# A change to a kernel

A Trainium2 kernel in raw Bass. Each change is traced through the code before it is run; then its result is given, and at the end why.

## The inputs

From the reference program:

~~~python
kernel_name = 'mk_sandwich_d1_jaxref_r2_9a5a61'
~~~

The reference program's inputs, by name, type and shape:

~~~text
L0_attn_x: float32 [2, 4096, 512]
L0_attn_w_qkv: float32 [1536, 512]
L0_attn_w_proj: float32 [512, 512]
L0_attn_b_proj: float32 [512]
L0_ffn_Wq: float32 [512, 512]
L0_ffn_Wk: float32 [512, 512]
L0_ffn_Wv: float32 [512, 512]
L0_ffn_Wqa: float32 [512, 64]
L0_ffn_Wqb: float32 [64, 512]
L0_ffn_Wka: float32 [512, 64]
L0_ffn_Wkb: float32 [64, 512]
L0_ffn_Wg1a: float32 [512, 16]
L0_ffn_Wg1b: float32 [16, 512]
L0_ffn_bg1: float32 [512]
L0_ffn_Wg2a: float32 [512, 16]
L0_ffn_Wg2b: float32 [16, 512]
L0_ffn_bg2: float32 [512]
L0_ffn_We: float32 [512, 4]
L0_ffn_Wga: float32 [512, 64]
L0_ffn_Wgb: float32 [64, 512]
L0_ffn_norm_w: float32 [64]
L0_ffn_Wo: float32 [512, 512]
~~~

## The kernel

This version passes the check below. Parts that the changes do not touch are left out, as marked.

~~~python
import concourse.bass as bass
from concourse import mybir
from contextlib import ExitStack
BATCH, SEQ, C = 2, 4096, 512
P = 128
KT = C // P
TILES = SEQ // P
GT = 4
GROUPS = TILES // GT
H1, D1 = 16, 32
H2, D2 = 8, 64
PAIRS = H2 // 2
NEXP = 4
REGION = 13060
PATHS = 1 + NEXP
LORA, GLR = 64, 16
# ... lines 17 to 21 left out
W_SCALE = 64.0
QZ_SCALE = 64.0
TINY = 1e-30
LS_SCALE = 16.0
# ... lines 26 to 37 left out
L_COLS = 2 * P + NEXP
def sandwich_kernel(nc, x_d, wqkv_d, wproj_d, bproj_d, wb_d, wl_d, ws_d, wo_d, nw_d, consts_d, out_d):
    f32, f16 = mybir.dt.float32, mybir.dt.float16
    ALU = mybir.AluOpType
    ACT = mybir.ActivationFunctionType
    X = mybir.AxisListType.X
# ... lines 44 to 49 left out
    with ExitStack() as ctx:
        def sb(name, *shape, dt=f32):
            return ctx.enter_context(nc.sbuf_tensor(name, [P, *shape], dt))
        wqk = sb("wqk", 2, KT, 2 * C, dt=f16)
        bproj = sb("bproj", C)
        wb = sb("wb", 2, KT, 3 * C, dt=f16)
        wl = sb("wl", 2, KT, L_COLS, dt=f16)
        ws = sb("ws", 2, 5, C, dt=f16)
        wo = sb("wo", 2, KT, C, dt=f16)
# ... lines 59 to 66 left out
        ident, causal, centred, halves = const("ident"), const("causal"), const("centred"), const("halves")
        blocks, score, one_rows = const("blocks"), const("score"), const("one_rows")
        mix = sb("mix", 2, KT, C, dt=f16)
        bias16 = sb("bias16", C, dt=f16)
        rk, ksum_q = sb("rk", KT), sb("ksum_q", KT)
        kden = sb("kden", KT, P)
        region = sb("region", REGION)
        region2 = sb("region2", REGION2)
        cursor = [0, 0]
        def cut(*shape, own=0, dt=f32):
            n = 1
            for k in shape:
                n *= k
            words = n // 2 if dt == f16 else n
            a = (region, region2)[own][:, cursor[own]:cursor[own] + words]
            cursor[own] += words
            if dt == f16:
                a = a.bitcast(f16)
            if len(shape) == 1:
                return a
            names = "abcd"[:len(shape)]
            return a.rearrange(f"p ({' '.join(names)}) -> p {' '.join(names)}", **dict(zip(names, shape)))
# ... lines 89 to 94 left out
        cursor[0] = 0
        moment = cut(KT, C)
        ctxT = cut(KT, P)
        cursor[0] = 2 * GT * C
        w_in = cut(KT, 2 * C)
        cursor[0] = 2 * GT * C
        mix_f = cut(KT, C)
        cursor[0] = 0
        qz, xn = cut(C), cut(2, C, dt=f16)
        xnT, qz16 = cut(2, KT, P, dt=f16), cut(2, KT, P, dt=f16)
# ... lines 105 to 107 left out
        ls16 = gch[:, 0:2 * C].bitcast(f16).rearrange("p (x a b) -> p x a b", x=2, a=2)
        v, vm = cut(2, C), cut(NEXP, C)
        ep1, em1, ep2, em2 = cut(C), cut(C), cut(C), cut(C)
        q1g, k1g, q2g, k2g = ep1, em1, ep2, em2
# ... lines 112 to 123 stand in the diff
        x4 = cut(GT, C, own=1)
        kacc = cut(2, C, own=1)
        assert cursor[1] <= REGION2, cursor
        cursor[1] = 0
# ... lines 128 to 130 left out
        cursor[1] = 0
# ... lines 132 to 134 left out
        decay = sb("decay", PAIRS, PATHS)
        exs = sb("exs", 2, PAIRS, PATHS, 2)
        og, og16, ogT = sb("og", C), sb("og16", 2, C, dt=f16), sb("ogT", 2, KT, P, dt=f16)
        osq = junk = og
# ... lines 139 to 145 stand in the diff
        xmean, wsum = sb("xmean", 1), sb("wsum", KT)
        lnv = sb("lnv", 3, 1)
        rstd = sb("rstd", 3, 1)
        lnv1, rstd1 = sb("lnv1", 1), sb("rstd1", 1)
# ... lines 150 to 156 stand in the diff
        bank = [psum[:, i, :] for i in range(8)]
        bank16 = [x.bitcast(f16) for x in bank]
        sems = {}
        def S(name):
            if name not in sems:
                sems[name] = ctx.enter_context(nc.semaphore(name))
            return sems[name]
        CREDITS = {
            "scalar": ["xT4_full", "kh_ok", "q_read", "xh_ok",
                       "xnT_ok", "low1_ok", "labi_ok", "lexp_ok", "abs_ok", "ex_ok", "ln_ok", "sig_ok",
# ... lines 167 to 178 stand in the diff
                S(name)
        def cur(n):
            return n + 2
        def prev(n):
            return n + 1
# ... lines 184 to 237 left out
        def _(pe):
            mm = nc.tensor.matmul
# ... lines 240 to 242 left out
            def mm3(out, lhs, rhs, start, stop):
# ... lines 244 to 261 stand in the diff
                if again:
# ... lines 263 to 268 left out
            def low_rank(n):
                pe.wait_ge(S("xnT_ok"), cur(n))
                for part in range(2):
                    for g in range(KT):
                        last = mm3(bank[7][:, part * P:(part + 1) * P], lambda x: wl[:, x, g, part * P:(part + 1) * P],
                            lambda x: xnT[:, x, g, :], g == 0, g == KT - 1)
                last.then_inc(S("low_pe"), 1)
# ... lines 276 to 288 stand in the diff
                mm(out, low[:, which, :], ws[:, 0, k, :], start=True, stop=False)
                return mm(out, low[:, which, :], ws[:, 1, k, :], start=False, stop=True)
            def gates(n):
                pe.wait_ge(S("low_ok"), cur(n))
                pe.wait_ge(S("am1_ok"), prev(n))
                pe.wait_ge(S("am2_ok"), prev(n))
                for k, which in ((0, 1), (1, 1), (2, 0)):
                    last = second(bank[4 + k], which, k)
                last.then_inc(S("g_pe"), 1)
            def wide(n, where, w0, done):
                for g in range(KT):
                    last = mm3(bank[where], lambda x: xnT[:, x, g, :], lambda x: wb[:, x, g, w0:w0 + C], g == 0, g == KT - 1)
                last.then_inc(S(done), 1)
# ... lines 302 to 329 stand in the diff
                    f = slice(pr * P, (pr + 1) * P)
                    for x in range(2):
                        mm(bank[1][:, pr * 10:pr * 10 + 2], ls16[:, x, 0, f], halves16[:, :], start=(x == 0), stop=(x == 1))
                    for x in range(2):
                        last = mm(bank[1][:, pr * 10 + 2:pr * 10 + 10], ls16[:, x, 1, f],
                                  hm[:, :, :].rearrange("p e h -> p (e h)"), start=(x == 0), stop=(x == 1))
# ... lines 336 to 348 stand in the diff
                    for odd in range(2):
                        h = slice(odd * D2, odd * D2 + D2)
                        last = mm(bank[where[odd]][:, pr * P:(pr + 1) * P], kT[h, pr, :], qT[h, pr, :], start=True, stop=True)
                last.then_inc(S("a_pe"), 1)
            def state_products(n, p, ahead):
                pe.wait_ge(S("vm_ok"), cur(n))
# ... lines 355 to 360 left out
                pe.wait_ge(S("e2_ok"), cur(n))
                if ahead:
                    pe.wait_ge(S("x1_ok"), cur(n + 1))
# ... lines 364 to 381 stand in the diff
                for pr in range(PAIRS):
                    for odd in range(2):
                        h = 2 * pr + odd
                        last = mm(bank[7][:, h * D2:(h + 1) * D2], am1[:, odd, pr, :], v[:, p, h * D2:(h + 1) * D2],
                                  start=False, stop=True, skip_group_check=True)
                last.then_inc(S("o_pe"), 1)
            def og_transpose(n):
                pe.wait_ge(S("og_ok"), cur(n))
# ... lines 390 to 399 left out
            def step(n, p, front=True, back=True, ahead=True):
                m, mp = n - 1, 1 - p
                if front:
                    low_rank(n)
# ... lines 404 to 425 stand in the diff
                    half_sums(n)
                if ahead:
# ... lines 428 to 436 left out
            with batches(pe) as b:
# ... lines 438 to 499 left out
                for g in range(KT):
# ... lines 501 to 507 stand in the diff
                step(n0, 0, back=False)
# ... lines 509 to 514 left out
        def _(act):
# ... lines 516 to 524 left out
            def rstd_of(n, k, src, eps):
                ac(junk[:, :], src, ACT.Square, accum_out=ss[:, k, :]).then_inc(S(f"ss{k}_ok"), 1)
                act.wait_ge(S(f"ss{k}_ok"), n + 1)
                ac(lnv[:, k, :], ss[:, k, :], ACT.Ln, bias=eps[:, :], scale=1.0 / C).then_inc(S(f"lnv{k}_ok"), 1)
                act.wait_ge(S(f"lnv{k}_ok"), n + 1)
                ac(rstd[:, k, :], lnv[:, k, :], ACT.Exp, scale=-0.5).then_inc(S(f"rstd{k}"), 1)
            def to_cols(n, dst, where, k, done):
                act.wait_ge(S("tr_pe"), n * 4 + 2 + k)
                ac(dst.rearrange("p a b -> p (a b)"), bank[where], ACT.Copy).then_inc(S(done), 1)
            def ahead_centre(n, p):
                act.wait_ge(S(f"xb{p}_in"), loads(n, p))
                ac(junk[:, :], xb[:, p, :], ACT.Copy, scale=1.0 / C, accum_out=xmean[:, :]).then_inc(S("xmean_ok"), 1)
                act.wait_ge(S("xmean_ok"), n + 1)
# ... lines 538 to 544 stand in the diff
                act.wait_ge(S("rstd1"), n + 1)
                act.wait_ge(S("t_pe"), prev(n))
                ac(xn[:, 0], x1[:, p, :], ACT.Copy, scale=rstd[:, 1, :]).then_inc(S("xnh_ok"), 1)
            def ahead_full(n, p):
                act.wait_ge(S("t_pe"), cur(n))
                act.wait_ge(S("q1_pe"), prev(n))
                ac(xnT.rearrange("p x a b -> p (x a b)"), bank16[7], ACT.Copy).then_inc(S("xnT_ok"), 1)
# ... lines 552 to 560 stand in the diff
                up, down = slice(0, LORA), slice(LORA, P)
# ... lines 562 to 564 left out
                ac(low[down, 3, :], parts[down, 1, :], ACT.Copy, scale=LOW_SCALE).then_inc(S("low1_ok"), 1)
            def front_label(n):
                act.wait_ge(S("lab_ok"), n + 1)
                act.wait_ge(S("rx_pe"), prev(n))
                ac(lab_i[:, :], ident16[:, :], ACT.Copy, scale=lab[:, :]).then_inc(S("labi_ok"), 1)
# ... lines 570 to 582 left out
            def front_sig_high(n):
                act.wait_ge(S("ls_ok"), cur(n))
                ac(ls16[:, 0].rearrange("p a b -> p (a b)"), logsig[:, 0:2, :].rearrange("p a b -> p (a b)"), ACT.Copy,
                   scale=LS_SCALE).then_inc(S("lsh_ok"), 1)
            def front_sig(n):
                ac(logsig[:, 2, :], logsig[:, 2, :], ACT.Exp).then_inc(S("sig_ok"), 1)
            def front_v(n, p):
                act.wait_ge(S("v_pe"), cur(n))
                ac(v[:, p, :], bank[1], ACT.Copy, scale=1.0 / W_SCALE).then_inc(S("v_ok"), 1)
            def front_ke(n):
                act.wait_ge(S("kd_ok"), cur(n))
                ac(kd, kd, ACT.Exp).then_inc(S("ke_ok"), 1)
            def front_exps(n):
                act.wait_ge(S("cum1_pe"), cur(n))
                act.wait_ge(S("tr_pe"), n * 4 + 1)
                act.wait_ge(S("u_pe"), prev(n))
# ... lines 599 to 606 stand in the diff
                ac(exs[:, p, :, :, :].rearrange("p a b c -> p (a b c)"), bank[1][:, 0:PAIRS * 10], ACT.Exp,
                   scale=1.0 / LS_SCALE).then_inc(S("exs_ok"), 1)
            def front_transposed(n):
# ... lines 610 to 624 stand in the diff
                act.wait_ge(S("oln_ok"), n + 1)
                ac(ors[:, :], oln[:, :], ACT.Exp, scale=-0.5).then_inc(S("ors_ok"), 1)
            def back_og(n):
                act.wait_ge(S("og_pe"), cur(n))
                act.wait_ge(S("wo_pe"), prev(n))
# ... lines 630 to 633 left out
            def step(n, p, front=True, back=True, ahead=True):
                m = n - 1
                if front:
                    front_low(n)
                    front_v(n, p)
                    front_label(n)
# ... lines 640 to 653 stand in the diff
                if back:
# ... lines 655 to 672 left out
            with batches(act) as b:
# ... lines 674 to 687 left out
                def query(g, m):
# ... lines 689 to 691 left out
                    ac(q4[:, :, m, :], bank[3].rearrange("p (t c) -> p t c", t=GT), ACT.Relu,
                       scale=1.0 / W_SCALE).then_inc(S("q_read"), 1)
# ... lines 694 to 738 left out
                n0 = b * TILES
# ... lines 740 to 755 left out
        def _(pool):
# ... lines 757 to 773 left out
            def row_sums(w, rows):
                half = C // 2
# ... lines 776 to 824 left out
            def add_keys(u):
# ... lines 826 to 839 stand in the diff
                nc.gpsimd.tensor_tensor(am1[:, :, :, :], am1[:, :, :, :], am2[:, :, :, :], ALU.add).then_inc(S("am_ok"), 1)
            def front_vm(n, p):
                pool.wait_ge(S("v_ok"), cur(n))
# ... lines 843 to 849 stand in the diff
                nc.gpsimd.tensor_tensor(kd.rearrange("p (h d) -> p h d", h=H2), kd.rearrange("p (h d) -> p h d", h=H2),
                                        kfac[:, :].unsqueeze(2).to_broadcast([P, H2, D2]), ALU.mult).then_inc(S("kr_ok"), 1)
                pool.wait_ge(S("e2_ok"), cur(n))
                pool.wait_ge(S("kr_ok"), cur(n))
                nc.gpsimd.tensor_tensor(k2g, kd, em2, ALU.mult).then_inc(S("k2g_ok"), 1)
            def front_state(n):
                pool.wait_ge(S("decay_ok"), n + 1)
# ... lines 857 to 872 stand in the diff
                    front_k2(n)
                    front_state(n)
            for b in range(BATCH):
# ... lines 876 to 891 left out
                n0 = b * TILES
# ... lines 893 to 899 left out
        def _(dve):
# ... lines 901 to 921 left out
            def heads(ap):
                return ap.rearrange("p (h d) -> p h d", h=H2)
            def wide(ap, n):
                return ap.unsqueeze(2).to_broadcast([ap.shape[0], ap.shape[1], n])
            def split(n, dst, src, high, done):
                ve.tensor_copy(dst[:, 0], src).then_inc(S(high), 1)
                dve.wait_ge(S(high), n + 1)
                ve.tensor_tensor(dst[:, 1], src, dst[:, 0], ALU.subtract).then_inc(S(done), 1)
            def ahead_residual(n, p, again=True):
                if again:
# ... lines 932 to 938 stand in the diff
            def back_masks(n):
# ... lines 940 to 946 stand in the diff
                dve.wait_ge(S("a_pe"), n * 2 + 3)
                dve.wait_ge(S("am_ok"), prev(n))
# ... lines 949 to 952 left out
            def back_carry1(n):
                dve.wait_ge(S("u_pe"), cur(n))
# ... lines 955 to 969 stand in the diff
                g, g_low, g_copy = slice(ROW_G, ROW_ONE), slice(0, 2 * GLR), slice(2 * GLR, 4 * GLR)
# ... lines 971 to 974 left out
                ve.tensor_scalar(low[g_copy, 1, :], parts[g, 0, :], LOW_SCALE, None, ALU.mult)
# ... lines 976 to 982 stand in the diff
                ve.tensor_scalar(ldiff[:, :], logits, lmax[:, :], None, ALU.subtract).then_inc(S("ldiff_ok"), 1)
# ... lines 984 to 996 stand in the diff
                dve.wait_ge(S("rr_ok"), n + 1)
                ve.tensor_scalar(rq[:, :], rr[:, :], D2 ** -0.5, None, ALU.mult).then_inc(S("rq_ok"), 1)
# ... lines 999 to 1011 stand in the diff
                dve.wait_ge(S("sil_ok"), prev(n))
                ve.scalar_tensor_tensor(flat(logsig), psum[:, 4:7, :].rearrange("p a b -> p (a b)"), 0.0, gch,
                                        ALU.min, ALU.subtract).then_inc(S("ls_ok"), 1)
            def front_sil(n, p):
                dve.wait_ge(S("sig_ok"), cur(n))
                ve.tensor_tensor(sil[:, p, :], bank[6], logsig[:, 2, :], ALU.mult).then_inc(S("sil_ok"), 1)
            def front_lslow(n):
                dve.wait_ge(S("lsh_ok"), n + 1)
                ve.scalar_tensor_tensor(flat(ls16[:, 1]), flat(logsig[:, 0:2, :]), LS_SCALE, flat(ls16[:, 0]),
# ... lines 1021 to 1032 stand in the diff
                dve.wait_ge(S("ksum_ok"), n + 1)
                ve.reciprocal(krec[:, :], ksum[:, :]).then_inc(S("krec_ok"), 1)
                dve.wait_ge(S("krec_ok"), n + 1)
                ve.tensor_scalar(kfac[:, :], krec[:, :], rr[:, :], None, ALU.mult).then_inc(S("kfac_ok"), 1)
            def front_gated_1(n):
# ... lines 1038 to 1044 stand in the diff
                dve.wait_ge(S("rq_ok"), n + 1)
                ve.scalar_tensor_tensor(q2g, bank[4], rq[:, :], ep2, ALU.mult, ALU.mult).then_inc(S("q2g_ok"), 1)
            def front_decay(n, p):
                dve.wait_ge(S("exs_ok"), cur(n))
                dve.wait_ge(S("state_ok"), prev(n))
                ve.tensor_tensor(decay[:, :, :], exs[:, 1 - p, :, :, 1], exs[:, p, :, :, 0], ALU.mult).then_inc(S("decay_ok"), 1)
            def ahead_qz(n, p):
# ... lines 1052 to 1058 stand in the diff
                dve.wait_ge(S("y_pe"), prev(n))
                split(n, qz16.rearrange("p x a b -> p x (a b)"), qz[:, :], "qzh_ok", "qz_ok")
            def back_norm(n):
                dve.wait_ge(S("osq_ok"), cur(n))
# ... lines 1063 to 1069 stand in the diff
            def back_split(n):
                dve.wait_ge(S("ogf_ok"), n + 1)
                dve.wait_ge(S("og_pe"), prev(n))
                split(n, og16[:, :, :], og[:, :], "ogh_ok", "og_ok")
            def back_out(n, p):
# ... lines 1075 to 1077 left out
                ve.scalar_tensor_tensor(ob[:, p, :], bank[7], rstd[:, 2, :], x1[:, p, :], ALU.mult, ALU.add).then_inc(S("out_ok"), 1)
            def step(n, p, front=True, back=True, ahead=True):
                m, mp = n - 1, 1 - p
# ... lines 1081 to 1087 left out
                    front_label(n)
# ... lines 1089 to 1103 stand in the diff
                    back_gated(m, mp)
# ... lines 1105 to 1121 left out
            with batches(dve) as b:
# ... lines 1123 to 1173 left out
                dve.wait_ge(S("ctx_pe"), b * 2 + 2)
# ... lines 1175 to 1182 stand in the diff
                n0 = b * TILES
                dve.wait_ge(S("mix_ok"), b * 2 + 1)
                ve.scalar_tensor_tensor(flat(mix[:, 1]), flat(mix_f), W_SCALE, flat(mix[:, 0]), ALU.mult, ALU.subtract).then_inc(S("mix_ok"), 1)
# ... lines 1186 to 1196 left out
def layouts(i):
    import numpy as np
    def tiles(w):
        return np.ascontiguousarray(w.reshape(w.shape[0] // P, P, w.shape[1]).transpose(1, 0, 2))
    a = {k: np.asarray(v) for k, v in i.items()}
    low = np.zeros((C, L_COLS), np.float32)
    low[:, 0:LORA] = a["L0_ffn_Wga"]
    low[:, ROW_G:ROW_G + GLR] = a["L0_ffn_Wg1a"]
    low[:, ROW_G + GLR:ROW_ONE] = a["L0_ffn_Wg2a"]
    low[:, P:P + LORA] = a["L0_ffn_Wqa"]
    low[:, P + LORA:2 * P] = a["L0_ffn_Wka"]
    low[:, 2 * P:] = a["L0_ffn_We"]
    second = np.zeros((P, 5, C), np.float32)
    for gate, (w, bias) in enumerate((("L0_ffn_Wg1b", "L0_ffn_bg1"), ("L0_ffn_Wg2b", "L0_ffn_bg2"))):
        for rows in range(0, ROW_ONE, 2 * GLR):
            second[rows + gate * GLR:rows + gate * GLR + GLR, gate] = a[w]
        second[ROW_ONE:ROW_ONE + 2, gate] = a[bias]
    for k, w in ((2, "L0_ffn_Wgb"), (3, "L0_ffn_Wqb"), (4, "L0_ffn_Wkb")):
        second[0:LORA, k] = second[LORA:, k] = a[w]
    cst = np.zeros((P, N_CONSTS), np.float32)
    s, t = np.arange(P)[:, None], np.arange(P)[None, :]
    def put(name, value):
        lo, hi = CONSTS[name]
# ... lines 1220 to 1230 left out
    return {
        "x": np.ascontiguousarray(a["L0_attn_x"].reshape(BATCH * SEQ, C)),
        "wqkv": tiles(a["L0_attn_w_qkv"].T),
        "wproj": tiles(a["L0_attn_w_proj"].T),
        "bproj": np.ascontiguousarray(np.broadcast_to(a["L0_attn_b_proj"][None], (P, C))),
        "wb": tiles(np.concatenate([a["L0_ffn_Wq"], a["L0_ffn_Wk"], a["L0_ffn_Wv"]], 1)),
        "wl": tiles(low),
        "ws": second,
        "wo": tiles(a["L0_ffn_Wo"]),
        "nw": np.ascontiguousarray(np.tile(a["L0_ffn_norm_w"], 2)[:, None]),
        "consts": cst,
    }
def kernel(**inputs):
    import numpy as np
# ... lines 1245 to 1253 left out
~~~

## The check

Each version is built for the chip and then run in the instruction-level simulator with its race detector on. The run must end, and the outputs must be finite and agree with the reference within bounds. A version can fail by a data race, a semaphore race, a deadlock, NaN or inf, wrong values, a read of memory that it has not written, or a refusal by the build. The simulator fills memory that was never written with NaN and refuses most reads of bytes that still belong to an earlier tile. The race detector takes semaphore waits and drains, with what follows from them, as order. Queue order serves between TensorE's matmuls and transposes, except in the row-tile case below; on another engine it does not order a compute instruction's write after an earlier compute instruction's read, whatever the distance. It also counts as data races, when nothing orders them, two engines on one PSUM bank and 32-partition quadrant, reads included; two matmuls from different row tiles of one tiling mode into one bank and quadrant; and two Pool instructions in which different Q7 cores both read or both write the same 16 partitions, the cores being counted from each operand's start partition. A wait on an engine's compute instruction covers its earlier compute instructions. Most reads of SBUF or PSUM bytes last written under another tensor's name are refused, padding included.

## Change 1, to the kernel above

~~~diff
--- before.py
+++ after.py
@@ -112,12 +112,13 @@
         kd = cut(C)
         q1T, k1T, q2T, k2T = cut(PAIRS, P), cut(PAIRS, P), cut(PAIRS, P), cut(PAIRS, P)
         assert cursor[0] <= REGION, cursor
-        qm = cut(NEXP, PAIRS, P, own=1)
         am1, am2 = cut(2, PAIRS, P, own=1), cut(2, PAIRS, P, own=1)
-        state = cut(PAIRS, PATHS, P, own=1)
-        carry = cut(PAIRS, PATHS, D2, own=1)
         sil, x1 = cut(2, C, own=1), cut(2, C, own=1)
-        loaded_at = cursor[1]
+        state0, statex = cut(PAIRS, P, own=1), cut(PAIRS, NEXP * D2, own=1)
+        carry0, carryx = cut(PAIRS, P, own=1), cut(PAIRS, NEXP * D2, own=1)
+        osum = cut(C, own=1)
+        loaded_at = max(cursor[1], KT * 3 * C + KT * L_COLS + 5 * C)
+        cursor[1] = loaded_at
         xb, qb, ob = cut(2, C, own=1), cut(2, KT, P, own=1), cut(2, C, own=1)
         assert cursor[1] <= REGION2, cursor
         cursor[1] = loaded_at
@@ -139,7 +140,6 @@
         same_c, same_d = sb("same_c", P), sb("same_d", P, dt=f16)
         ones16 = sb("ones16", P, dt=f16)
         centred16, halves16 = sb("centred16", P, dt=f16), sb("halves16", 2, dt=f16)
-        mb = sb("mb", NEXP, P)
         lab_i = sb("lab_i", P, dt=f16)
         eps_z, eps_y = sb("eps_z", 1), sb("eps_y", 1)
         ss = sb("ss", 3, 1)
@@ -150,7 +150,7 @@
         st1, mv1 = sb("st1", 6), sb("mv1", 2)
         ones = sb("ones", 1)
         lmax, ldiff, lexp, lsum, rr, rq = sb("lmax", 1), sb("ldiff", 4), sb("lexp", 4), sb("lsum", 1), sb("rr", 1), sb("rq", 1)
-        lscore, lab, m4, hm = sb("lscore", 4), sb("lab", 1), sb("m4", 4), sb("hm", NEXP, 2, dt=f16)
+        lscore, lab, m4, hm = sb("lscore", 4), sb("lab", 1), sb("m4", 2, 4), sb("hm", NEXP, 2, dt=f16)
         kmax, ksum, krec, kfac = sb("kmax", H2), sb("ksum", H2), sb("krec", H2), sb("kfac", H2)
         oms, oln, ors = sb("oms", H2), sb("oln", H2), sb("ors", H2)
         psum = ctx.enter_context(nc.psum_tensor("psum", [P, 8, 512], f32))
@@ -167,12 +167,12 @@
                        "v_ok", "ke_ok", "e1_ok", "e2_ok", "exs_ok", "q1T_ok", "k1T_ok", "q2T_ok", "k2T_ok",
                        "osq_ok", "ogT_ok", "z_ok", "xc_ok", "xnh_ok", "x1m_ok"],
             "vector": ["xn8_ok", "xf_ok", "kl_ok", "low_ok", "x1_ok", "xn_ok", "am1_ok", "am2_ok", "carry1_ok", "carry_ok", "ldiff_ok",
-                       "same_ok", "mb_ok", "ls_ok", "lsl_ok", "sil_ok", "kd_ok", "k1g_ok", "q1g_ok", "q2g_ok",
+                       "same_ok", "osum_ok", "ls_ok", "lsl_ok", "sil_ok", "kd_ok", "k1g_ok", "q1g_ok", "q2g_ok",
                        "qz_ok", "on_ok", "og_ok", "out_ok", "hm_ok"],
             "tensor": ["xT4_pe", "q_pe", "k_pe", "moment_pe", "y_pe", "tr_pe", "a_pe", "t_pe", "u_pe", "low_pe",
-                       "inter_pe", "rx_pe", "route_pe", "g_pe", "o_pe", "k2_pe", "q1_pe", "q2_pe", "cum1_pe", "cum_pe", "sum_pe",
+                       "ia_pe", "ib_pe", "inter_pe", "rx_pe", "route_pe", "g_pe", "o_pe", "k2_pe", "q1_pe", "q2_pe", "cum1_pe", "cum_pe", "sum_pe",
                        "den_pe", "og_pe", "wo_pe", "v_pe"],
-            "gpsimd": ["kacc_ok", "qm_ok", "am_ok", "vm_ok", "kr_ok", "k2g_ok", "state_ok"],
+            "gpsimd": ["kacc_ok", "am_ok", "vm_ok", "kr_ok", "k2g_ok", "state_ok"],
         }
         for names in CREDITS.values():
             for name in names:
@@ -244,18 +244,20 @@
                 mm(out, lhs(0), rhs(0), start=start, stop=False)
                 mm(out, lhs(0), rhs(1), start=False, stop=False)
                 return mm(out, lhs(1), rhs(0), start=False, stop=stop)
-            def den(n, p, ahead=True):
+            def den(n, p, ahead=True, back=True):
                 pe.wait_ge(S(f"qb{p}_in"), loads(n, p))
+                if back:
+                    pe.wait_ge(S("sel_ok"), (n - 2) * 8 + 8)
                 if ahead:
                     pe.wait_ge(S("carry_ok"), n)
                 for g in range(KT):
-                    last = mm(bank[3][:, g * P:(g + 1) * P], kden[:, g, :], qb[:, p, g, :], start=True, stop=True)
+                    last = mm(bank[0][:, g * P:(g + 1) * P], kden[:, g, :], qb[:, p, g, :], start=True, stop=True)
                 last.then_inc(S("den_pe"), 1)
             def y_mm(n):
                 pe.wait_ge(S("qz_ok"), cur(n))
-                mm(bank[3], ones16[:, :], bias16[:, :], start=True, stop=False)
+                mm(bank[0], ones16[:, :], bias16[:, :], start=True, stop=False)
                 for g in range(KT):
-                    last = mm3(bank[3], lambda x: qz16[:, x, g, :], lambda x: mix[:, x, g, :], False, g == KT - 1)
+                    last = mm3(bank[0], lambda x: qz16[:, x, g, :], lambda x: mix[:, x, g, :], False, g == KT - 1)
                 last.then_inc(S("y_pe"), 1)
             def xn_transpose(n, again=True):
                 pe.wait_ge(S("xn_ok"), cur(n))
@@ -276,13 +278,13 @@
             def route(n):
                 pe.wait_ge(S("am1_ok"), prev(n))
                 for g in range(KT):
-                    last = mm3(bank[0][:, P:P + NEXP], lambda x: xnT[:, x, g, :], lambda x: wl[:, x, g, 2 * P:],
+                    last = mm3(bank[2][:, 0:NEXP], lambda x: xnT[:, x, g, :], lambda x: wl[:, x, g, 2 * P:],
                                g == 0, g == KT - 1)
                 last.then_inc(S("route_pe"), 1)
             def label_bc(n):
                 pe.wait_ge(S("labi_ok"), cur(n))
-                pe.wait_ge(S("ldiff_ok"), cur(n))
-                mm(bank[0][:, 0:P], ones16[:, :], lab_i[:, :], start=True, stop=True).then_inc(S("rx_pe"), 1)
+                pe.wait_ge(S("low_ok"), cur(n))
+                mm(bank[7][:, 2 * P:3 * P], ones16[:, :], lab_i[:, :], start=True, stop=True).then_inc(S("rx_pe"), 1)
             def second(out, which, k):
                 if which == 1:
                     return mm(out, low[:, 1, :], ws[:, 0, k, :], start=True, stop=True)
@@ -302,28 +304,35 @@
             def project_v(n):
                 pe.wait_ge(S("carry1_ok"), prev(n))
                 wide(n, 1, 2 * C, "v_pe")
-            def project_k2(n):
-                pe.wait_ge(S("v_ok"), cur(n))
-                second(bank[1], 3, 4).then_inc(S("k2_pe"), 1)
-            def project_k(n):
-                pe.wait_ge(S("mb_ok"), cur(n))
+            def project_k2(n, back):
+                pe.wait_ge(S("carry_ok"), prev(n))
+                if back:
+                    pe.wait_ge(S("sel_ok"), (n - 1) * 8 + 4)
+                second(bank[3], 3, 4).then_inc(S("k2_pe"), 1)
+            def project_k(n, back):
+                pe.wait_ge(S("ldiff_ok"), cur(n))
+                if back:
+                    pe.wait_ge(S("sel_ok"), (n - 1) * 8 + 4)
                 for g in range(KT):
-                    mm3(bank[0], lambda x: xnT[:, x, g, :], lambda x: wb[:, x, g, C:2 * C], g == 0, g == KT - 1)
+                    mm3(bank[2], lambda x: xnT[:, x, g, :], lambda x: wb[:, x, g, C:2 * C], g == 0, g == KT - 1)
             def project_q2(n):
                 pe.wait_ge(S("ls_ok"), cur(n))
                 second(bank[4], 2, 3).then_inc(S("q2_pe"), 1)
             def project_q1(n):
                 pe.wait_ge(S("ls_ok"), cur(n))
                 wide(n, 5, 0, "q1_pe")
-            def cumulate(n):
+            def cumulate(n, back):
+                pe.wait_ge(S("v_ok"), cur(n))
+                if back:
+                    pe.wait_ge(S("sel_ok"), (n - 1) * 8 + 8)
                 pe.wait_ge(S("lsl_ok"), cur(n))
                 pe.wait_ge(S("same_ok"), cur(n))
                 pe.wait_ge(S("hm_ok"), cur(n))
                 pe.wait_ge(S("kd_ok"), cur(n))
                 pe.wait_ge(S("carry_ok"), prev(n))
                 for gate, weights, done in ((0, centred16[:, :], "cum1_pe"), (1, same_d[:, :], "cum_pe")):
-                    mm(bank[1 + gate], weights, ls16[:, 0, gate, :], start=True, stop=False)
-                    mm(bank[1 + gate], weights, ls16[:, 1, gate, :], start=False, stop=True).then_inc(S(done), 1)
+                    mm(bank[1 + 2 * gate], weights, ls16[:, 0, gate, :], start=True, stop=False)
+                    mm(bank[1 + 2 * gate], weights, ls16[:, 1, gate, :], start=False, stop=True).then_inc(S(done), 1)
             def half_sums(n):
                 pe.wait_ge(S("e1_ok"), cur(n))
                 for pr in range(PAIRS):
@@ -336,13 +345,13 @@
                 last.then_inc(S("sum_pe"), 1)
             def transposes(n):
                 pe.wait_ge(S("sil_ok"), cur(n))
-                for src, where, ready in ((q1g, 5, "q1g_ok"), (k1g, 0, "k1g_ok"), (q2g, 4, "q2g_ok"), (k2g, 6, "k2g_ok")):
+                for src, where, ready in ((q1g, 5, "q1g_ok"), (k1g, 2, "k1g_ok"), (q2g, 4, "q2g_ok"), (k2g, 6, "k2g_ok")):
                     pe.wait_ge(S(ready), cur(n))
                     for g in range(PAIRS):
                         last = nc.tensor.transpose(bank[where][:, g * P:(g + 1) * P], src[:, g * P:(g + 1) * P], ident)
                     last.then_inc(S("tr_pe"), 1)
             def scores(n, path):
-                kT, qT, where, k_ready, q_ready = ((k1T, q1T, (0, 5), "k1T_ok", "q1T_ok"), (k2T, q2T, (4, 6), "k2T_ok", "q2T_ok"))[path]
+                kT, qT, where, k_ready, q_ready = ((k1T, q1T, (2, 5), "k1T_ok", "q1T_ok"), (k2T, q2T, (4, 6), "k2T_ok", "q2T_ok"))[path]
                 pe.wait_ge(S(q_ready), cur(n))
                 pe.wait_ge(S(k_ready), cur(n))
                 for pr in range(PAIRS):
@@ -364,18 +373,31 @@
                 for pr in range(PAIRS):
                     for odd in range(2):
                         h = 2 * pr + odd
-                        last = mm(psum[odd * D2:odd * D2 + D2, 2 + pr // 2, (pr % 2) * 256:(pr % 2) * 256 + 256],
+                        last = mm(psum[odd * D2:odd * D2 + D2, 3 * (pr // 2), (pr % 2) * 256:(pr % 2) * 256 + 256],
                                   k2g[:, h * D2:(h + 1) * D2], vm[:, :, h * D2:(h + 1) * D2], start=True, stop=True)
                 last.then_inc(S("u_pe"), 1)
-            def inter(n):
+            def inter(n, front):
+                pe.wait_ge(S("state_ok"), cur(n))
+                pe.wait_ge(S("q2T_ok"), cur(n))
+                pe.wait_ge(S("am1_ok"), cur(n))
+                pe.wait_ge(S("carry_ok"), cur(n))
+                if front:
+                    pe.wait_ge(S("ldiff_ok"), cur(n + 1))
+                for half, done in ((0, "ia_pe"), (1, "ib_pe")):
+                    if half and front:
+                        pe.wait_ge(S("v_ok"), cur(n + 1))
+                    for head in (0, 3, 2, 1):
+                        pr, odd = 2 * half + head // 2, head % 2
+                        h = slice(odd * D2, odd * D2 + D2)
+                        last = mm(psum[:, 2 - 2 * half + head // 2, odd * 256:odd * 256 + 256], q2T[h, pr, :], statex[h, pr, :],
+                                  start=True, stop=True)
+                    last.then_inc(S(done), 1)
                 pe.wait_ge(S("out_ok"), prev(n))
-                pe.wait_ge(S("state_ok"), cur(n))
-                pe.wait_ge(S("qm_ok"), cur(n))
+                if front:
+                    pe.wait_ge(S("same_ok"), cur(n + 1))
                 for pr in range(PAIRS):
-                    for path in range(PATHS):
-                        q = q1T[:, pr, :] if path == 0 else qm[:, path - 1, pr, :]
-                        last = mm(bank[7][:, pr * P:(pr + 1) * P], q, state[:, pr, path, :],
-                                  start=(pr == 0 and path == 0), stop=False, skip_group_check=True)
+                    last = mm(bank[7][:, pr * P:(pr + 1) * P], q1T[:, pr, :], state0[:, pr, :],
+                              start=(pr == 0), stop=False, skip_group_check=True)
                 last.then_inc(S("inter_pe"), 1)
             def intra(n, p):
                 pe.wait_ge(S("am_ok"), cur(n))
@@ -404,22 +426,22 @@
                     route(n)
                     project_v(n)
                     gates(n)
-                    project_k2(n)
                     label_bc(n)
                 if back:
-                    inter(m)
+                    inter(m, front)
                     intra(m, mp)
                 if front:
-                    project_k(n)
+                    project_k2(n, back)
+                    project_k(n, back)
                 if ahead:
-                    den(n + 1, mp)
+                    den(n + 1, mp, back=back)
                 if front:
                     project_q1(n)
                 if back:
                     og_transpose(m)
                 if front:
                     project_q2(n)
-                    cumulate(n)
+                    cumulate(n, back)
                 if back:
                     out_mm(m)
                 if front:
@@ -501,7 +523,7 @@
                     mm(bank[(1, 2, 3, 4)[g]], ctxT[:, g, :], wproj[:, g, :], start=True, stop=True).then_inc(S("mix_pe"), 1)
                 pe.wait_ge(S("mix_f_ok"), b + 1)
                 n0 = b * TILES
-                den(n0, 0, ahead=False)
+                den(n0, 0, ahead=False, back=False)
                 pe.wait_ge(S("mix_ok"), b * 2 + 2)
                 y_mm(n0)
                 xn_transpose(n0, again=False)
@@ -538,7 +560,7 @@
                 ac(xb[:, p, :], xb[:, p, :], ACT.Identity, bias=xmean[:, :], scale=-1.0).then_inc(S("xc_ok"), 1)
             def ahead_norm1(n):
                 act.wait_ge(S("y_pe"), cur(n))
-                rstd_of(n, 0, bank[3], eps_y)
+                rstd_of(n, 0, bank[0], eps_y)
             def ahead_norm2(n, p):
                 act.wait_ge(S("x1_ok"), cur(n))
                 rstd_of(n, 1, x1[:, p, :], zero_eps)
@@ -552,9 +574,9 @@
                 ac(x1[:, p, :], x1[:, p, :], ACT.Identity, bias=xmean[:, :]).then_inc(S("x1m_ok"), 1)
             def ahead_z(n):
                 act.wait_ge(S("den_pe"), cur(n))
-                ac(bank[3], bank[3], ACT.Ln, bias=eps_z[:, :]).then_inc(S("zln_ok"), 1)
+                ac(bank[0], bank[0], ACT.Ln, bias=eps_z[:, :]).then_inc(S("zln_ok"), 1)
                 act.wait_ge(S("zln_ok"), n + 1)
-                ac(bank[3], bank[3], ACT.Exp, scale=-1.0).then_inc(S("z_ok"), 1)
+                ac(bank[0], bank[0], ACT.Exp, scale=-1.0).then_inc(S("z_ok"), 1)
             def front_low(n):
                 act.wait_ge(S("low_pe"), cur(n))
                 act.wait_ge(S("q2_pe"), prev(n))
@@ -599,8 +621,8 @@
                 ac(ep1, bank[1], ACT.Exp, scale=1.0 / LS_SCALE)
                 ac(em1, bank[1], ACT.Exp, scale=-1.0 / LS_SCALE).then_inc(S("e1_ok"), 1)
                 act.wait_ge(S("cum_pe"), cur(n))
-                ac(ep2, bank[2], ACT.Exp, scale=1.0 / LS_SCALE)
-                ac(em2, bank[2], ACT.Exp, scale=-1.0 / LS_SCALE).then_inc(S("e2_ok"), 1)
+                ac(ep2, bank[3], ACT.Exp, scale=1.0 / LS_SCALE)
+                ac(em2, bank[3], ACT.Exp, scale=-1.0 / LS_SCALE).then_inc(S("e2_ok"), 1)
             def front_exs(n, p):
                 act.wait_ge(S("sum_pe"), cur(n))
                 act.wait_ge(S("state_ok"), prev(n))
@@ -610,15 +632,14 @@
                 act.wait_ge(S("inter_pe"), prev(n))
                 act.wait_ge(S("a_pe"), n * 2 + 1)
                 to_cols(n, q1T, 5, 0, "q1T_ok")
-                to_cols(n, k1T, 0, 1, "k1T_ok")
+                to_cols(n, k1T, 2, 1, "k1T_ok")
             def front_transposed2(n):
-                act.wait_ge(S("qm_ok"), prev(n))
                 to_cols(n, q2T, 4, 2, "q2T_ok")
                 to_cols(n, k2T, 6, 3, "k2T_ok")
             def back_square(n):
-                act.wait_ge(S("o_pe"), cur(n))
+                act.wait_ge(S("osum_ok"), cur(n))
                 act.wait_ge(S("og_ok"), prev(n))
-                ac(osq[:, :], bank[7], ACT.Square).then_inc(S("osq_ok"), 1)
+                ac(osq[:, :], osum, ACT.Square).then_inc(S("osq_ok"), 1)
             def back_rms(n):
                 act.wait_ge(S("oms_ok"), n + 2)
                 ac(oln[:, :], oms[:, :], ACT.Ln, bias=zero_eps[:, :], scale=1.0 / D2).then_inc(S("oln_ok"), 1)
@@ -640,14 +661,12 @@
                     front_gates(n, 0)
                     front_router(n)
                     front_gates(n, 1)
+                    front_sig_high(n)
+                if back:
+                    back_square(m)
+                    back_rms(m)
+                if front:
                     front_ke(n)
-                if back:
-                    back_square(m)
-                if front:
-                    front_sig_high(n)
-                if back:
-                    back_rms(m)
-                if front:
                     front_sig(n)
                 if ahead:
                     ahead_z(n + 1)
@@ -826,14 +845,6 @@
                 pool.wait_ge(S("kl_ok"), cur(u))
                 pool.wait_ge(S("kacc_ok"), prev(u))
                 nc.gpsimd.tensor_tensor(kacc, kacc, k16, ALU.add).then_inc(S("kacc_ok"), 1)
-            def back_qm(n):
-                pool.wait_ge(S("q2T_ok"), cur(n))
-                pool.wait_ge(S("mb_ok"), cur(n))
-                pool.wait_ge(S("state_ok"), cur(n))
-                pool.wait_ge(S("inter_pe"), prev(n))
-                for e in range(NEXP):
-                    last = nc.gpsimd.tensor_tensor(qm[:, e, :, :], q2T, mb[:, e, :].unsqueeze(1).to_broadcast([P, PAIRS, P]), ALU.mult)
-                last.then_inc(S("qm_ok"), 1)
             def back_am(n):
                 pool.wait_ge(S("am2_ok"), cur(n))
                 pool.wait_ge(S("am1_ok"), cur(n))
@@ -843,7 +854,7 @@
                 pool.wait_ge(S("hm_ok"), cur(n))
                 wait_alone(pool, S("u_pe"), prev(n))
                 for e in range(NEXP):
-                    last = nc.gpsimd.tensor_scalar(vm[:, e, :], v[:, p, :], m4[:, e:e + 1], 1.0, ALU.mult, ALU.mult)
+                    last = nc.gpsimd.tensor_scalar(vm[:, e, :], v[:, p, :], m4[:, p, e:e + 1], 1.0, ALU.mult, ALU.mult)
                 last.then_inc(S("vm_ok"), 1)
             def front_k2(n):
                 pool.wait_ge(S("kfac_ok"), n + 1)
@@ -857,16 +868,12 @@
                 pool.wait_ge(S("inter_pe"), prev(n))
                 pool.wait_ge(S("carry_ok"), prev(n))
                 pool.wait_ge(S("vm_ok"), cur(n))
-                for odd, done in ((0, "state_half"), (1, "state_ok")):
-                    h = slice(odd * D2, odd * D2 + D2)
-                    if odd:
-                        pool.wait_ge(S("state_half"), n + 1)
-                    nc.gpsimd.tensor_tensor(state[h, :, :, h], carry[h, :, :, :],
-                                            decay[h, :, :].unsqueeze(3).to_broadcast([D2, PAIRS, PATHS, D2]),
-                                            ALU.mult).then_inc(S(done), 1)
+                nc.gpsimd.tensor_tensor(state0, carry0, decay[:, :, 0].unsqueeze(2).to_broadcast([P, PAIRS, P]), ALU.mult)
+                nc.gpsimd.tensor_tensor(statex.rearrange("p a (e d) -> p a e d", e=NEXP), carryx.rearrange("p a (e d) -> p a e d", e=NEXP),
+                                        decay[:, :, 1:PATHS].unsqueeze(3).to_broadcast([P, PAIRS, NEXP, D2]),
+                                        ALU.mult).then_inc(S("state_ok"), 1)
             def step(n, p, front=True, back=True):
                 if back:
-                    back_qm(n - 1)
                     back_am(n - 1)
                 if front:
                     front_vm(n, p)
@@ -932,7 +939,7 @@
                     dve.wait_ge(S("out_ok"), n)
                 dve.wait_ge(S("rstd0"), n + 1)
                 dve.wait_ge(S("xc_ok"), cur(n))
-                ve.scalar_tensor_tensor(x1[:, p, :], bank[3], rstd[:, 0, :], xb[:, p, :], ALU.mult, ALU.subtract).then_inc(S("x1_ok"), 1)
+                ve.scalar_tensor_tensor(x1[:, p, :], bank[0], rstd[:, 0, :], xb[:, p, :], ALU.mult, ALU.subtract).then_inc(S("x1_ok"), 1)
             def ahead_low(n, p):
                 dve.wait_ge(S("xnh_ok"), cur(n))
                 ve.scalar_tensor_tensor(xn[:, 1], x1[:, p, :], rstd[:, 1, :], xn[:, 0], ALU.mult, ALU.subtract).then_inc(S("xn_ok"), 1)
@@ -940,7 +947,7 @@
                 dve.wait_ge(S("a_pe"), n * 2 + 2)
                 dve.wait_ge(S("o_pe"), prev(n))
                 for odd in range(2):
-                    last = ve.tensor_tensor(am1[:, odd, :, :], bank[(0, 5)[odd]].rearrange("p (a b) -> p a b", a=PAIRS),
+                    last = ve.tensor_tensor(am1[:, odd, :, :], bank[(2, 5)[odd]].rearrange("p (a b) -> p a b", a=PAIRS),
                                             causal.unsqueeze(1).to_broadcast([P, PAIRS, P]), ALU.mult)
                 last.then_inc(S("am1_ok"), 1)
             def back_masks2(n):
@@ -955,15 +962,30 @@
                 dve.wait_ge(S("state_ok"), cur(n))
                 for odd in range(2):
                     h = slice(odd * D2, odd * D2 + D2)
-                    last = ve.tensor_tensor(carry[h, :, 0, :], bank[1][h, 0:PAIRS * D2].rearrange("p (a b) -> p a b", a=PAIRS),
-                                            state[h, :, 0, h], ALU.add)
+                    last = ve.tensor_tensor(carry0[h, :, h], bank[1][h, 0:PAIRS * D2].rearrange("p (a b) -> p a b", a=PAIRS),
+                                            state0[h, :, h], ALU.add)
                 last.then_inc(S("carry1_ok"), 1)
             def back_carry(n):
-                for odd in range(2):
-                    h = slice(odd * D2, odd * D2 + D2)
-                    last = ve.tensor_tensor(carry[h, :, 1:PATHS, :], psum[h, 2:4, :].rearrange("p a (r e d) -> p (a r) e d", r=2, e=NEXP),
-                                            state[h, :, 1:PATHS, h], ALU.add)
-                last.then_inc(S("carry_ok"), 1)
+                ve.tensor_tensor(carryx.rearrange("p (a r) c -> p a (r c)", a=2), psum[:, 0:4:3, :],
+                                 statex.rearrange("p (a r) c -> p a (r c)", a=2), ALU.add).then_inc(S("carry_ok"), 1)
+            def back_select(n, p):
+                dve.wait_ge(S("osq_ok"), prev(n))
+                dve.wait_ge(S("on_ok"), prev(n))
+                for half in range(2):
+                    dve.wait_ge(S(("ia_pe", "ib_pe")[half]), cur(n))
+                    to = osum[:, half * 256:half * 256 + 256].rearrange("p (h d) -> p h d", h=H2 // 2)
+                    of = psum[:, 2 - 2 * half:4 - 2 * half, :].rearrange("p b (r e d) -> p (b r) e d", r=2, e=NEXP)
+                    for e in range(NEXP):
+                        if e == 0:
+                            step_ = ve.tensor_scalar(to, of[:, :, e, :], m4[:, p, e:e + 1], None, ALU.mult)
+                        else:
+                            dve.wait_ge(S("sel_ok"), n * 8 + half * 4 + e)
+                            step_ = ve.scalar_tensor_tensor(to, of[:, :, e, :], m4[:, p, e:e + 1], to, ALU.mult, ALU.add)
+                        step_.then_inc(S("sel_ok"), 1)
+            def back_join(n):
+                dve.wait_ge(S("o_pe"), cur(n))
+                dve.wait_ge(S("sel_ok"), n * 8 + 8)
+                ve.tensor_tensor(osum, bank[7], osum, ALU.add).then_inc(S("osum_ok"), 1)
             def front_low(n):
                 dve.wait_ge(S("low1_ok"), cur(n))
                 up, down = slice(0, LORA), slice(LORA, P)
@@ -976,7 +998,7 @@
                 ve.scalar_tensor_tensor(low[up, 3, :], parts[down, 1, :], LOW_SCALE, low[down, 3, :], *minus).then_inc(S("low_ok"), 1)
             def front_router(n):
                 dve.wait_ge(S("route_pe"), cur(n))
-                logits = bank[0][:, P:P + NEXP]
+                logits = bank[2][:, 0:NEXP]
                 ve.reduce_max(lmax[:, :], logits, X).then_inc(S("lmax_ok"), 1)
                 dve.wait_ge(S("lmax_ok"), n + 1)
                 ve.scalar_tensor_tensor(lscore[:, :], logits, lmax[:, :], score, ALU.is_equal, ALU.mult).then_inc(S("lscore_ok"), 1)
@@ -984,13 +1006,13 @@
             def front_label(n):
                 dve.wait_ge(S("lscore_ok"), n + 1)
                 ve.reduce_max(lab[:, :], lscore[:, :], X).then_inc(S("lab_ok"), 1)
-            def front_onehot(n):
+            def front_onehot(n, p):
                 dve.wait_ge(S("lab_ok"), n + 1)
                 dve.wait_ge(S("vm_ok"), prev(n))
-                ve.tensor_scalar(m4[:, :], score, lab[:, :], None, ALU.is_equal).then_inc(S("m4_ok"), 1)
+                ve.tensor_scalar(m4[:, p, :], score, lab[:, :], None, ALU.is_equal).then_inc(S("m4_ok"), 1)
                 dve.wait_ge(S("m4_ok"), n + 1)
                 dve.wait_ge(S("sum_pe"), prev(n))
-                ve.tensor_tensor(hm[:, :, :], wide(m4[:, :], 2), halves.unsqueeze(1).to_broadcast([P, NEXP, 2]), ALU.mult).then_inc(S("hm_ok"), 1)
+                ve.tensor_tensor(hm[:, :, :], wide(m4[:, p, :], 2), halves.unsqueeze(1).to_broadcast([P, NEXP, 2]), ALU.mult).then_inc(S("hm_ok"), 1)
             def front_prob(n):
                 dve.wait_ge(S("lexp_ok"), cur(n))
                 ve.reciprocal(rr[:, :], lsum[:, :]).then_inc(S("rr_ok"), 1)
@@ -999,13 +1021,9 @@
             def front_masks(n):
                 dve.wait_ge(S("rx_pe"), cur(n))
                 dve.wait_ge(S("cum_pe"), prev(n))
-                row = bank[0][:, 0:P]
+                row = bank[7][:, 2 * P:3 * P]
                 ve.scalar_tensor_tensor(same_d[:, :], row, lab[:, :], centred, ALU.is_equal, ALU.mult)
                 ve.scalar_tensor_tensor(same_c[:, :], row, lab[:, :], causal, ALU.is_equal, ALU.mult).then_inc(S("same_ok"), 1)
-                dve.wait_ge(S("qm_ok"), prev(n))
-                for e in range(NEXP):
-                    last = ve.tensor_scalar(mb[:, e, :], row, float(NEXP - e), None, ALU.is_equal)
-                last.then_inc(S("mb_ok"), 1)
             def front_logsig(n):
                 dve.wait_ge(S("ln_ok"), cur(n))
                 dve.wait_ge(S("sum_pe"), prev(n))
@@ -1021,12 +1039,12 @@
                                         ALU.mult, ALU.subtract).then_inc(S("lsl_ok"), 1)
             def front_kmax(n):
                 dve.wait_ge(S("k2_pe"), cur(n))
-                ve.reduce_max(kmax[:, :], heads(bank[1]), X).then_inc(S("kmax_ok"), 1)
+                ve.reduce_max(kmax[:, :], heads(bank[3]), X).then_inc(S("kmax_ok"), 1)
             def front_kdiff(n):
                 dve.wait_ge(S("kmax_ok"), n + 1)
                 dve.wait_ge(S("kr_ok"), prev(n))
                 dve.wait_ge(S("k2g_ok"), prev(n))
-                ve.tensor_tensor(heads(kd), heads(bank[1]), wide(kmax[:, :], D2), ALU.subtract).then_inc(S("kd_ok"), 1)
+                ve.tensor_tensor(heads(kd), heads(bank[3]), wide(kmax[:, :], D2), ALU.subtract).then_inc(S("kd_ok"), 1)
             def front_kfac(n):
                 dve.wait_ge(S("ke_ok"), cur(n))
                 ve.reduce_sum(ksum[:, :], heads(kd), X).then_inc(S("ksum_ok"), 1)
@@ -1038,7 +1056,7 @@
                 dve.wait_ge(S("e1_ok"), cur(n))
                 dve.wait_ge(S("q1_pe"), cur(n))
                 ve.scalar_tensor_tensor(q1g, bank[5], D2 ** -0.5 / W_SCALE, ep1, ALU.mult, ALU.mult).then_inc(S("q1g_ok"), 1)
-                ve.scalar_tensor_tensor(k1g, bank[0], 1.0 / W_SCALE, em1, ALU.mult, ALU.mult).then_inc(S("k1g_ok"), 1)
+                ve.scalar_tensor_tensor(k1g, bank[2], 1.0 / W_SCALE, em1, ALU.mult, ALU.mult).then_inc(S("k1g_ok"), 1)
             def front_gated_q2(n):
                 dve.wait_ge(S("e2_ok"), cur(n))
                 dve.wait_ge(S("q2_pe"), cur(n))
@@ -1052,7 +1070,7 @@
                 dve.wait_ge(S("z_ok"), cur(n))
                 for g in range(KT):
                     last = ve.scalar_tensor_tensor(qz[:, g * P:(g + 1) * P], qb[:, p, g, :], ksum_q[:, g:g + 1],
-                                                   bank[3][:, g * P:(g + 1) * P], ALU.mult, ALU.mult)
+                                                   bank[0][:, g * P:(g + 1) * P], ALU.mult, ALU.mult)
                 last.then_inc(S("qzf_ok"), 1)
             def ahead_qz_split(n):
                 dve.wait_ge(S("qzf_ok"), n + 1)
@@ -1063,7 +1081,7 @@
                 ve.reduce_sum(oms[:, :], heads(osq[:, :]), X).then_inc(S("oms_ok"), 1)
             def back_normed(n, p):
                 dve.wait_ge(S("ors_ok"), n + 1)
-                ve.tensor_tensor(heads(og[:, :]), heads(bank[7]), wide(ors[:, :], D2), ALU.mult).then_inc(S("on_ok"), 1)
+                ve.tensor_tensor(heads(og[:, :]), heads(osum), wide(ors[:, :], D2), ALU.mult).then_inc(S("on_ok"), 1)
             def back_gated(n, p):
                 dve.wait_ge(S("on_ok"), cur(n))
                 ve.tensor_tensor(og[:, :], og[:, :], sil[:, p, :], ALU.mult).then_inc(S("ogf_ok"), 1)
@@ -1089,15 +1107,21 @@
                 if back:
                     back_carry(m)
                 if front:
-                    front_onehot(n)
+                    front_onehot(n, p)
                     front_masks(n)
-                    front_kmax(n)
-                    front_kdiff(n)
+                if back:
+                    back_select(m, mp)
+                if front:
                     front_prob(n)
                     front_logsig(n)
                 if back:
+                    back_join(m)
+                if front:
+                    front_kmax(n)
+                if back:
                     back_norm(m)
                 if front:
+                    front_kdiff(n)
                     front_lslow(n)
                 if back:
                     back_normed(m, mp)
@@ -1175,8 +1199,8 @@
                 ve.scalar_tensor_tensor(ctxT, bank[0].rearrange("p (g m) -> p g m", g=KT), 1.0 / W_SCALE,
                                         blocks.unsqueeze(1).to_broadcast([P, KT, P]), ALU.mult, ALU.mult).then_inc(S("ctx_ok"), 1)
                 dve.wait_ge(S("late_split"), 1)
-                ve.memset(state, 0.0)
-                ve.memset(carry, 0.0).then_inc(S("carry_zero"), 1)
+                ve.memset(carry0, 0.0)
+                ve.memset(carryx, 0.0).then_inc(S("carry_zero"), 1)
                 dve.wait_ge(S("carry_zero"), b + 1)
                 dve.wait_ge(S("mix_f_ok"), b + 1)
                 ve.tensor_scalar(flat(mix[:, 0]), flat(mix_f), W_SCALE, None, ALU.mult).then_inc(S("mix_ok"), 1)
~~~

### Trace

1. The hunks in order.
- Layout: `qm`, `state`, `carry` go; `state0`, `statex`, `carry0`, `carryx`, `osum` come; `loaded_at` becomes a max. `mb` goes; `m4` becomes [2, 4].
- Credits: `mb_ok` and `qm_ok` go; `osum_ok`, `ia_pe`, `ib_pe` come. `sel_ok` has no credit.
- PE: `den` and `y_mm` move to bank 0; `route` to bank 2; the label row to bank 7 columns 256:384; `project_k2` to bank 3; `project_k` to bank 2; the second cumulative product to bank 3; k1 transposes and even path-0 scores to bank 2; expert state products to banks 0 and 3; `inter` is rewritten; the step is reordered.
- ACT: bank numbers follow, and `back_square` reads `osum`.
- Pool: `back_qm` is removed; the state update stays two instructions, now one for `state0` and one for `statex`.
- DVE: banks follow; `back_carry` is merged; `back_select` and `back_join` are new; the mask copies go; two memsets replace two.

2. `sel_ok` counts. For tile n, `back_select` increments 8 times, each later link waiting at `n * 8 + half * 4 + e`. Tile 0: the second instruction waits at 1, the third at 2, the fourth at 3; half 1 starts at value 4 and waits at 5, 6, 7. PE's `project_k2(n)` waits at (n-1)*8+4: for n=1 that is 4, so half 0, banks 2 and 3, has been read. `den(n+1)` asks (n+1-2)*8+8: for n=1 that is 8, bank 0 read. `cumulate(1)` asks 8 before bank 1. For tile 31, `back_join` asks 31*8+8 = 256, the total of tiles 0 to 31. Only DVE increments, each after the previous for the chain links. The counts agree.

3. Could `m4` be overwritten under `back_select`? `front_onehot(n, p)` writes slot p, and `back_select(m, mp)` reads slot mp = 1-p. Slot p was last read for tile n-2, whose join waits at sel 8. The two slots keep them apart.

4. `osum`: who writes it before reading? e=0 writes each 256-column half with `tensor_scalar`; e=1..3 add; `back_join` waits `o_pe` and sel n*8+8, then increments `osum_ok`. ACT squares after `osum_ok`. The next tile's select waits `osq_ok` and `on_ok` of the previous tile. All 512 columns are written under this name first.

5. Expert state layout. `state_products` writes bank `3 * (pr // 2)`, column (pr%2)*256: pr 0, 1 in bank 0 and pr 2, 3 in bank 3. `psum[:, 0:4:3, :]` picks banks 0 and 3, and `(a r)` gives pr = 2a+r. Partitions odd*64 hold the odd head in both operands. Match. Bank 0 is released by the kept wait on `x1_ok` of n+1, and bank 3 by `e2_ok`. `carry0` and `carryx` are zeroed in full; `state0` and `statex` are written in full by Pool from them, so the off-diagonal blocks of `state0` stay 0 times decay.

6. Pool removals. `back_qm` waited on `q2T_ok` and `inter_pe`; `inter` now waits on `q2T_ok` itself. `front_transposed` waits `inter_pe` of the previous tile ahead of the q2T write on ACT, and that increment comes after both expert halves on PE. The wait covers the earlier PE reads of `q2T` and `statex`. `front_state` also waits `inter_pe`.

7. Deadlock question: `inter(m, front)` waits `ldiff_ok`, `v_ok` and `same_ok` of n, plus `carry_ok` of m. DVE runs `back_carry(m)`, then masks needing `rx_pe`, which PE issues in `label_bc` before `inter`. `back_select` needs `ia_pe` and `ib_pe`, which need nothing later on DVE. `front_kdiff` needs `osq_ok` through `back_norm`; ACT's `back_square` needs only `osum_ok` after `front_sig_high`. PE reaches `intra` before `cumulate`. No cycle among printed lines.

8. Bank 7: the label row shares the bank with the low-rank parts. `label_bc` waits `low_ok`, DVE's last read of the parts; `inter` waits `same_ok` before its bank 7 products. The order holds.

9. The new expert products in `inter`: `mm(psum[:, 2 - 2 * half + head // 2, odd * 256:odd * 256 + 256], q2T[h, pr, :], statex[h, pr, :])`, with h = partitions 0:64 for even and 64:128 for odd. K is 64 and the output spans 128 partitions, so the row tile starts at 0 or 64, in one tiling mode. For half 0 the loop order 0, 3, 2, 1 gives:
- head 0: rows 0-63, bank 2, columns 0:256
- head 3: rows 64-127, bank 3, columns 256:512
- head 2: rows 0-63, bank 3, columns 0:256
- head 1: rows 64-127, bank 2, columns 256:512
For half 1 the same holds with banks 0 and 1.

10. Question: is anything between head 3 and head 2? Both write bank 3, all four quadrants, from row tiles 64 and 0. No semaphore wait or drain stands between them; the only wait inside the loop is at the start of half 1. Head 0 and head 1 are likewise unordered in bank 2. The Trainium skill's page on PSUM states that two TensorE writes from different row tiles of one tiling mode into one bank and quadrant collide, and that software must order them. Disjoint columns do not help, since the collision goes by bank and quadrant. Queue order does not serve across row tiles in this check either.

11. Do other row-tiled products share this pattern? `scores` puts even heads in `where[0]` and odd heads in `where[1]`, banks 2 and 5 or 4 and 6, so each bank sees one row tile. The full-height `state0` product has K = 128. So only the new loop mixes row tiles in a bank, and the interleaved order leaves head 3 directly followed by head 2.

12. Weighing. Counts, slot parity, zeroing and queue cycles close on the printed lines. The mixed row tiles in banks 2, 3, 0 and 1 occur at the first `inter` call, tile 0 of batch 0, on every schedule, with nothing ordering them. The forecast is a reported data race on a PSUM bank before any output comparison.

Verdict before the run: it fails with a data race (chance of passing: 6 in 100).

### Result

The version failed with a data race.

~~~text
PsumBankConflict: PSUM bank conflict (core 0): PE WRITE(psum) and the earlier PE WRITE(psum) both use PSUM bank 3, partitions 0-31, and nothing orders them: the earlier instruction is PE instruction #1690 and engine PE is only synchronized with PE instructions through #1683. PSUM collision: two Tensor Engine matmuls from different row tiles (stationary operands at SBUF partitions 64 and 0, tiling mode 64x128) write the same PSUM bank quadrant (partitions 0-127 and 0-127) without ordering. The PE array runs different row tiles of one tiling mode concurrently; on trn2 this is NRT error 1004 (PSUM_COLLISION) at 4 or more fp32 columns per matmul and silently wrong sums at 1-2 columns.
Prior Instruction I-1599 :  PE Matmult out=[dt.float32@psum_set+1792:[[4096, 128], [1, 256]]] in=[dt.float32@region2_set+840448:[[13056, 64], [1, 256]], dt.float32@region_set+848000:[[13060, 64], [1, 128]]] start_tensor_calc=True stop_tensor_calc=True tile_size=(64, 128) tile_position=(64, 0) 
Current Instruction I-1600 :  PE Matmult out=[dt.float32@psum_set+1536:[[4096, 128], [1, 256]]] in=[dt.float32@region2_set+4864:[[13056, 64], [1, 256]], dt.float32@region_set+12160:[[13060, 64], [1, 128]]] start_tensor_calc=True stop_tensor_calc=True tile_size=(64, 128) tile_position=(0, 0) 
~~~

## Trying a fix

Steps 9 and 10 found this: head 3, #1690 from partition 64, and head 2, from partition 0, both write bank 3 unordered. Grouping heads by row tile, with one wait between the groups, orders both banks of each half and keeps the layout `back_select` reads.

~~~diff
--- before.py
+++ after.py
@@ -387,5 +387,8 @@
                     if half and front:
                         pe.wait_ge(S("v_ok"), cur(n + 1))
-                    for head in (0, 3, 2, 1):
+                    for head in (0, 2, 1, 3):
+                        if head == 1:
+                            last.then_inc(S("ie_pe"), 1)
+                            pe.wait_ge(S("ie_pe"), n * 2 + half + 1)
                         pr, odd = 2 * half + head // 2, head % 2
                         h = slice(odd * D2, odd * D2 + D2)
~~~

Heads 0 and 2 finish before heads 1 and 3 start, so neither bank of a half has two row tiles open. The new semaphore has no credit and rises twice per tile, so the waits ask 1, 2, then 3, 4. It is raised only by the preceding matmul, so no deadlock or counting race follows. The remaining risk is a second fault in the reordered steps, or in left-out lines at the batch boundary. Chance of passing: 75 in 100.

The patched version passed the check.

The run confirms that one wait per half, with its uncredited count, closes the conflict and that no second fault shows in this check; the patched version was not run on a chip. It cures the fault: head 0 precedes head 1 in one bank, and head 2 precedes head 3 in the other. It gives up the overlap of head 3 with head 0, and of head 1 with head 2, which used different banks. No other printed place needs mending.

## Why change 1 failed

The rule comes from the Trainium skill's page on PSUM: two matmuls from different row tiles of one tiling mode must not write one bank and quadrant unordered, whatever their columns.

The original `inter` took full-height `q1T`/`qm` with `state[:, pr, path, :]`, so no row tiles arose.

The fault would be met on a chip too: the page reports error 1004 at 4 or more fp32 columns per matmul, and these have 256. Not run on a chip.

The trace in hindsight. The forecast before the first run was right, and steps 9 and 10 decided it: they named the message's pair and found no wait between.

Step 7 is false in "ACT's `back_square` needs only `osum_ok` after `front_sig_high`": it also has `act.wait_ge(S("og_ok"), prev(n))`, a wait on the previous tile.

The `sel_ok` counts of step 2 (4 and 8 on PE, and 256 in `back_join`) recount correctly.

Step 11's "only the new loop mixes row tiles in a bank" rested partly on left-out PE lines. The pass of the patched version settles that doubt for this check. It likewise settles, for this check, the doubts of steps 3 to 8, since the patch left the lines they rest on alone, apart from the order within each half.

To carry over. When a matmul's operands are cut to fewer than 128 partitions, list for each bank and quadrant the row tile of every product written there. Where two row tiles of one tiling mode meet in one bank and quadrant, require order from a wait or a drain between them, whatever their columns.
